# Splitting the tensor-engine transposes of embedding rows and batch sums into two 64-row halves over two PSUM banks, with regrouped vector copies

A Trainium2 kernel in raw Bass, reviewed for correctness before it was run.

## The reference

~~~python
import numpy as np
import jax
import jax.numpy as jnp
def _softmax(x, axis=-1):
    return jax.nn.softmax(x, axis=axis)
def _gelu(x):
    return jax.nn.gelu(x, approximate=True)
def _silu(x):
    return jax.nn.silu(x)
def _sigmoid(x):
    return jax.nn.sigmoid(x)
def _layernorm(x, axis=-1, eps=1e-05):
    m = jnp.mean(x, axis=axis, keepdims=True)
    v = jnp.var(x, axis=axis, keepdims=True)
    return (x - m) / jnp.sqrt(v + eps)
def _scatter_add(tgt, idx, src, axis=0):
    return tgt.at[idx].add(src)
def _segment_sum(src, seg, n):
    return jax.ops.segment_sum(src, seg, n)
kernel_name = 'mk_dlrm_tower_d1_rec_r8_ef8a60'
def setup_inputs(seed: int=0):
    np.random.seed(seed)
    _w = jnp.asarray
    def _rec_inputs():
        import jax
        import jax.numpy as jnp
        _tk = jax.random.key(seed)
        dense_ctx = jax.random.normal(jax.random.fold_in(_tk, 190), (2048, 16), jnp.float32)
        ids = jnp.stack([jax.random.randint(jax.random.fold_in(_tk, 200 + f), (2048,), 0, v, jnp.int32) for f, v in enumerate([125000, 12500, 12500, 1250, 1250, 125000, 12500, 12500, 1000, 125000, 12500, 12500, 1000, 1000, 1250, 12500, 1000, 12500, 1250, 1000, 1000, 1250, 1000, 1250, 1000, 1250, 1000, 1000, 1000, 1250, 1250, 1000])], axis=1)
        tbl_0 = 0.05 * jax.random.normal(jax.random.fold_in(_tk, 500 + 0), (125000, 64), jnp.float32)
        tbl_1 = 0.05 * jax.random.normal(jax.random.fold_in(_tk, 500 + 1), (12500, 64), jnp.float32)
        tbl_2 = 0.05 * jax.random.normal(jax.random.fold_in(_tk, 500 + 2), (12500, 64), jnp.float32)
        tbl_3 = 0.05 * jax.random.normal(jax.random.fold_in(_tk, 500 + 3), (1250, 64), jnp.float32)
        tbl_4 = 0.05 * jax.random.normal(jax.random.fold_in(_tk, 500 + 4), (1250, 64), jnp.float32)
        tbl_5 = 0.05 * jax.random.normal(jax.random.fold_in(_tk, 500 + 5), (125000, 64), jnp.float32)
        tbl_6 = 0.05 * jax.random.normal(jax.random.fold_in(_tk, 500 + 6), (12500, 64), jnp.float32)
        tbl_7 = 0.05 * jax.random.normal(jax.random.fold_in(_tk, 500 + 7), (12500, 64), jnp.float32)
        tbl_8 = 0.05 * jax.random.normal(jax.random.fold_in(_tk, 500 + 8), (1000, 64), jnp.float32)
        tbl_9 = 0.05 * jax.random.normal(jax.random.fold_in(_tk, 500 + 9), (125000, 64), jnp.float32)
        tbl_10 = 0.05 * jax.random.normal(jax.random.fold_in(_tk, 500 + 10), (12500, 64), jnp.float32)
        tbl_11 = 0.05 * jax.random.normal(jax.random.fold_in(_tk, 500 + 11), (12500, 64), jnp.float32)
        tbl_12 = 0.05 * jax.random.normal(jax.random.fold_in(_tk, 500 + 12), (1000, 64), jnp.float32)
        tbl_13 = 0.05 * jax.random.normal(jax.random.fold_in(_tk, 500 + 13), (1000, 64), jnp.float32)
        tbl_14 = 0.05 * jax.random.normal(jax.random.fold_in(_tk, 500 + 14), (1250, 64), jnp.float32)
        tbl_15 = 0.05 * jax.random.normal(jax.random.fold_in(_tk, 500 + 15), (12500, 64), jnp.float32)
        tbl_16 = 0.05 * jax.random.normal(jax.random.fold_in(_tk, 500 + 16), (1000, 64), jnp.float32)
        tbl_17 = 0.05 * jax.random.normal(jax.random.fold_in(_tk, 500 + 17), (12500, 64), jnp.float32)
        tbl_18 = 0.05 * jax.random.normal(jax.random.fold_in(_tk, 500 + 18), (1250, 64), jnp.float32)
        tbl_19 = 0.05 * jax.random.normal(jax.random.fold_in(_tk, 500 + 19), (1000, 64), jnp.float32)
        tbl_20 = 0.05 * jax.random.normal(jax.random.fold_in(_tk, 500 + 20), (1000, 64), jnp.float32)
        tbl_21 = 0.05 * jax.random.normal(jax.random.fold_in(_tk, 500 + 21), (1250, 64), jnp.float32)
        tbl_22 = 0.05 * jax.random.normal(jax.random.fold_in(_tk, 500 + 22), (1000, 64), jnp.float32)
        tbl_23 = 0.05 * jax.random.normal(jax.random.fold_in(_tk, 500 + 23), (1250, 64), jnp.float32)
        tbl_24 = 0.05 * jax.random.normal(jax.random.fold_in(_tk, 500 + 24), (1000, 64), jnp.float32)
        tbl_25 = 0.05 * jax.random.normal(jax.random.fold_in(_tk, 500 + 25), (1250, 64), jnp.float32)
        tbl_26 = 0.05 * jax.random.normal(jax.random.fold_in(_tk, 500 + 26), (1000, 64), jnp.float32)
        tbl_27 = 0.05 * jax.random.normal(jax.random.fold_in(_tk, 500 + 27), (1000, 64), jnp.float32)
        tbl_28 = 0.05 * jax.random.normal(jax.random.fold_in(_tk, 500 + 28), (1000, 64), jnp.float32)
        tbl_29 = 0.05 * jax.random.normal(jax.random.fold_in(_tk, 500 + 29), (1250, 64), jnp.float32)
        tbl_30 = 0.05 * jax.random.normal(jax.random.fold_in(_tk, 500 + 30), (1250, 64), jnp.float32)
        tbl_31 = 0.05 * jax.random.normal(jax.random.fold_in(_tk, 500 + 31), (1000, 64), jnp.float32)
        _rk = jax.random.fold_in(_tk, 7)
        W_top1 = 0.0441942 * jax.random.normal(jax.random.fold_in(_tk, 801), (512, 512), jnp.float32)
        W_top2 = 0.0441942 * jax.random.normal(jax.random.fold_in(_tk, 802), (512, 256), jnp.float32)
        W_top3 = 0.0625 * jax.random.normal(jax.random.fold_in(_tk, 803), (256, 1), jnp.float32)
        b_top1 = jnp.zeros((512,), jnp.float32)
        b_top2 = jnp.zeros((256,), jnp.float32)
        return (dense_ctx, ids, tbl_0, tbl_1, tbl_2, tbl_3, tbl_4, tbl_5, tbl_6, tbl_7, tbl_8, tbl_9, tbl_10, tbl_11, tbl_12, tbl_13, tbl_14, tbl_15, tbl_16, tbl_17, tbl_18, tbl_19, tbl_20, tbl_21, tbl_22, tbl_23, tbl_24, tbl_25, tbl_26, tbl_27, tbl_28, tbl_29, tbl_30, tbl_31, W_top1, b_top1, W_top2, b_top2, W_top3)
    dense_ctx, ids, tbl_0, tbl_1, tbl_2, tbl_3, tbl_4, tbl_5, tbl_6, tbl_7, tbl_8, tbl_9, tbl_10, tbl_11, tbl_12, tbl_13, tbl_14, tbl_15, tbl_16, tbl_17, tbl_18, tbl_19, tbl_20, tbl_21, tbl_22, tbl_23, tbl_24, tbl_25, tbl_26, tbl_27, tbl_28, tbl_29, tbl_30, tbl_31, W_top1, b_top1, W_top2, b_top2, W_top3 = _rec_inputs()
    def _L0_rec_setup():
        import jax, jax.numpy as jnp
        import numpy as np
        B, F, E = (512, 32, 64)
        P = F * (F - 1) // 2
        key = jax.random.key(seed)
        k1, k2 = jax.random.split(key)
        x = jax.random.normal(k1, (B, F, E), dtype=jnp.float32)
        kernel = jax.random.normal(k2, (E, P, E), dtype=jnp.float32) * 0.05
        return {'x': x, 'kernel': kernel}
    _L0_rec_all = _L0_rec_setup()
    _L0_rec_in = {k: v for k, v in _L0_rec_all.items() if k in ('kernel',)}
    del _L0_rec_all
    return {'dense_ctx': dense_ctx, 'ids': ids, 'tbl_0': tbl_0, 'tbl_1': tbl_1, 'tbl_2': tbl_2, 'tbl_3': tbl_3, 'tbl_4': tbl_4, 'tbl_5': tbl_5, 'tbl_6': tbl_6, 'tbl_7': tbl_7, 'tbl_8': tbl_8, 'tbl_9': tbl_9, 'tbl_10': tbl_10, 'tbl_11': tbl_11, 'tbl_12': tbl_12, 'tbl_13': tbl_13, 'tbl_14': tbl_14, 'tbl_15': tbl_15, 'tbl_16': tbl_16, 'tbl_17': tbl_17, 'tbl_18': tbl_18, 'tbl_19': tbl_19, 'tbl_20': tbl_20, 'tbl_21': tbl_21, 'tbl_22': tbl_22, 'tbl_23': tbl_23, 'tbl_24': tbl_24, 'tbl_25': tbl_25, 'tbl_26': tbl_26, 'tbl_27': tbl_27, 'tbl_28': tbl_28, 'tbl_29': tbl_29, 'tbl_30': tbl_30, 'tbl_31': tbl_31, 'W_top1': W_top1, 'b_top1': b_top1, 'W_top2': W_top2, 'b_top2': b_top2, 'W_top3': W_top3, 'L0_rec_kernel': _L0_rec_in['kernel']}
def reference(dense_ctx, ids, tbl_0, tbl_1, tbl_2, tbl_3, tbl_4, tbl_5, tbl_6, tbl_7, tbl_8, tbl_9, tbl_10, tbl_11, tbl_12, tbl_13, tbl_14, tbl_15, tbl_16, tbl_17, tbl_18, tbl_19, tbl_20, tbl_21, tbl_22, tbl_23, tbl_24, tbl_25, tbl_26, tbl_27, tbl_28, tbl_29, tbl_30, tbl_31, W_top1, b_top1, W_top2, b_top2, W_top3, L0_rec_kernel):
    import jax
    import jax.numpy as jnp
    def _L0_rec_ref(x, kernel):
        import jax, jax.numpy as jnp
        import numpy as np
        B, F, E = (512, 32, 64)
        P = F * (F - 1) // 2
        nf = x.shape[1]
        row_idx, col_idx = np.triu_indices(nf, k=1)
        p = x[:, row_idx, :]
        q = x[:, col_idx, :]
        kp = jnp.einsum('bpe,fpe,bpf->bp', p, kernel, q)
        return kp
    e = jnp.stack([tbl_0[ids[:, 0]], tbl_1[ids[:, 1]], tbl_2[ids[:, 2]], tbl_3[ids[:, 3]], tbl_4[ids[:, 4]], tbl_5[ids[:, 5]], tbl_6[ids[:, 6]], tbl_7[ids[:, 7]], tbl_8[ids[:, 8]], tbl_9[ids[:, 9]], tbl_10[ids[:, 10]], tbl_11[ids[:, 11]], tbl_12[ids[:, 12]], tbl_13[ids[:, 13]], tbl_14[ids[:, 14]], tbl_15[ids[:, 15]], tbl_16[ids[:, 16]], tbl_17[ids[:, 17]], tbl_18[ids[:, 18]], tbl_19[ids[:, 19]], tbl_20[ids[:, 20]], tbl_21[ids[:, 21]], tbl_22[ids[:, 22]], tbl_23[ids[:, 23]], tbl_24[ids[:, 24]], tbl_25[ids[:, 25]], tbl_26[ids[:, 26]], tbl_27[ids[:, 27]], tbl_28[ids[:, 28]], tbl_29[ids[:, 29]], tbl_30[ids[:, 30]], tbl_31[ids[:, 31]]], axis=1)
    z = _L0_rec_ref(e, L0_rec_kernel)
    z = z.reshape(z.shape[0], -1)
    h = jnp.concatenate([z, dense_ctx], axis=1)
    h = jnp.maximum(h @ W_top1 + b_top1, 0.0)
    h = jnp.maximum(h @ W_top2 + b_top2, 0.0)
    y = h @ W_top3
    return y
_drawn_inputs = setup_inputs
def setup_inputs(seed=0):
    import zlib
    import numpy as np
    out = dict(_drawn_inputs(seed))
    spreads = {'b_top1': (0.0, 0.1), 'b_top2': (0.0, 0.1)}
    factors = {'tbl_0': 6.413,
     'tbl_1': 5.931,
     'tbl_2': 5.79,
     'tbl_3': 5.841,
     'tbl_4': 4.74,
     'tbl_5': 6.029,
     'tbl_6': 5.631,
     'tbl_7': 5.011,
     'tbl_8': 5.646,
     'tbl_9': 5.807,
     'tbl_10': 5.564,
     'tbl_11': 5.427,
     'tbl_12': 5.258,
     'tbl_13': 5.173,
     'tbl_14': 5.735,
     'tbl_15': 5.652,
     'tbl_16': 5.334,
     'tbl_17': 5.952,
     'tbl_18': 5.013,
     'tbl_19': 5.405,
     'tbl_20': 5.226,
     'tbl_21': 5.622,
     'tbl_22': 5.976,
     'tbl_23': 5.897,
     'tbl_24': 5.938,
     'tbl_25': 5.478,
     'tbl_26': 5.614,
     'tbl_27': 5.534,
     'tbl_28': 5.855,
     'tbl_29': 5.589,
     'tbl_30': 5.66,
     'tbl_31': 6.04}
    for name, (base, spread) in spreads.items():
        noise = np.random.default_rng([zlib.crc32(name.encode()), seed]).standard_normal(out[name].shape)
        drawn = base * np.exp(spread * noise) if base else spread * noise
        out[name] = jnp.asarray(drawn.astype(out[name].dtype))
    for name, factor in factors.items():
        out[name] = (out[name] * factor).astype(out[name].dtype)
    return out
~~~

## The kernel before

This version passed the check below.

~~~python
import itertools
from contextlib import ExitStack
import concourse.bass as bass
from concourse import mybir
F32 = mybir.dt.float32
I32 = mybir.dt.int32
ALU = mybir.AluOpType
ACT = mybir.ActivationFunctionType
B, F, E = 2048, 32, 64
DENSE, H1, H2 = 16, 512, 256
P = 128
N = 512
TILES = N // P
CHUNKS = B // N
SEGMENTS = ((0, 0, 2), (0, 2, 4), (1, 0, 4), (2, 0, 4), (3, 0, 4))
PAIRS = F // 2
KEPT = 4
ROW_RING = 4
XT_RING = 22
Y_RING = 3
PRODUCT_RING = 4
BATCH_RING = 4
Z_RING = 4
SPECIALS = PAIRS // 4
BATCH_Q = tuple(range(KEPT, PAIRS))
MIXED = 4
SPECIAL_BEHIND = {5: 0, 8: 1, 12: 2}
GRAIN = 4
DVE_SHARE = (7, 4, 5, 6, 5)
BURSTS = (
    "05010 11020 22040 31010 01010 30010 42010 40010 32040 40020 34040 40010 61000 24040 32040 42030",
    "30020 43030 40020 42050 60000 30010 32000 42000 30000 50010 32351T 42440 41140 41001 51200 40000",
    "31002 40240 42130 40130 42241 41130 41130 40130 40020 40130 40140 42010 42010 42010 40040 42000T",
    "40140 42130 40130 41140 42330 41130 41230 40240 40110 40130 41100 40130 41130 40141 42001 42340",
    "41001 40230 42130 40140T 41230 41230 40130 42131 41340 41330 40130 40020 40132 40140 40230 40130",
    "40100 50200 30000T",
)
def chunk(g):
    return SEGMENTS[g][0]
def tiles(g):
    return range(SEGMENTS[g][1], SEGMENTS[g][2])
def half(g):
    return len(tiles(g)) < TILES
def columns(g):
    return slice(SEGMENTS[g][1] * P, SEGMENTS[g][2] * P)
def first_of(c):
    return min(g for g in range(len(SEGMENTS)) if chunk(g) == c)
def last_of(c):
    return max(g for g in range(len(SEGMENTS)) if chunk(g) == c)
def stored_duos():
    duos = []
    for q in range(1, PAIRS):
        duos += [("block", s, q) for s in range(q)]
        if q % 4 == 3:
            duos.append(("special", q // 4, None))
    return duos
def duo_order():
    duos = []
    for q in range(1, PAIRS):
        own = [("block", s, q) for s in range(q) if s >= KEPT or q not in BATCH_Q]
        if 1 < q < KEPT:
            own[0:2] = own[1], own[0]
        if q in SPECIAL_BEHIND:
            own.append(("special", SPECIAL_BEHIND[q], None))
        elif q == PAIRS - 1:
            own.insert(4, ("special", SPECIALS - 1, None))
        duos += own
    return duos
STORED = stored_duos()
PLACE = {duo: d for d, duo in enumerate(STORED)}
DUO = duo_order()
DUOS = len(DUO)
QUADS = DUOS // 2
Z_QUADS = P // 8
Z_BANKS = -(-QUADS // Z_QUADS)
LAST_ROWS = 2 * (QUADS - (Z_BANKS - 1) * Z_QUADS)
PIECES = [(0, 4)] + [(d, d + 8) for d in range(4, len(STORED), 8)]
LAYERS = ([(1, n, kb) for n in range(4) for kb in range(4)] + [(2, n, kb) for n in range(2) for kb in range(4)]
          + [(3, 0, kb) for kb in range(2)])
GROUPS = 7
BANK_ENDS = [min(QUADS, Z_QUADS * (kb + 1)) - 1 for kb in range(Z_BANKS)]
def top_pair(duo):
    return duo[2] if duo[0] == "block" else 4 * duo[1] + 3
def units_of(g, quad):
    pair = (2 * quad, 2 * quad + 1)
    if half(g) and all(DUO[a][0] == "block" for a in pair):
        return [("quad", g, quad)]
    return [("duo", g, a) for a in pair]
def unit_duos(unit):
    return (unit[2],) if unit[0] == "duo" else (2 * unit[2], 2 * unit[2] + 1)
def burst_order(bursts):
    units = [unit for g in range(len(SEGMENTS)) for quad in range(QUADS) for unit in units_of(g, quad)]
    pairs = [(g, q) for g in range(len(SEGMENTS)) for q in range(PAIRS)]
    steps, layers, batches, quads, towers = [], [], [], [], 0
    def take(queue, count):
        assert count <= len(queue)
        taken = queue[:count]
        del queue[:count]
        return taken
    for burst in bursts:
        duos, turns, before, fill, behind = map(int, burst[:5])
        for unit in take(units, duos):
            steps.append(unit)
            if unit[0] == "quad" or unit[2] % 2:
                quads.append((unit[1], unit_duos(unit)[-1] // 2))
        steps += take(layers, before)
        turned = take(pairs, turns)
        batches += [("batch", g, q, t) for g, q in turned if q in BATCH_Q for t in tiles(g)]
        while turned:
            g, q = turned[0]
            count = 2 if turned[1:2] == [(g, q + 1)] and (chunk(g) * PAIRS + q + 1) % XT_RING else 1
            steps.append(("turn", g, tuple(q for _, q in take(turned, count))))
        if burst[5:]:
            steps.append(("turn_batch", towers))
            towers += 1
        steps += take(batches, fill)
        steps += take(layers, behind)
        for g, quad in take(quads, len(quads)):
            if quad == (Z_BANKS - 1) * Z_QUADS:
                steps.append(("mix", g))
            steps.append(("sum", g, quad))
            if quad == QUADS - 1 and g == last_of(chunk(g)) and chunk(g) < CHUNKS - 1:
                layers += [("layer", chunk(g)) + piece for piece in LAYERS]
    assert not (units or pairs or batches or layers or quads) and towers == CHUNKS
    return steps
ORDER = burst_order(" ".join(BURSTS).split())
UNIT = [step for step in ORDER if step[0] in ("duo", "quad", "batch", "turn", "turn_batch")]
UNIT_OF = {step: g for g, step in enumerate(UNIT)}
TURN_OF = {(unit[1], q): g for g, unit in enumerate(UNIT) if unit[0] == "turn" for q in unit[2]}
DUO_UNIT = {(unit[1], a): unit for unit in UNIT if unit[0] in ("duo", "quad") for a in unit_duos(unit)}
PRODUCT = [unit for unit in UNIT if unit[0] in ("duo", "quad")]
PRODUCT_OF = {unit: n for n, unit in enumerate(PRODUCT)}
SUM_OF = {step[1:]: n for n, step in enumerate(step for step in ORDER if step[0] == "sum")}
BATCH = [unit for unit in UNIT if unit[0] == "batch"]
BATCH_OF = {unit: n for n, unit in enumerate(BATCH)}
DVE_SUMS = {unit for n, unit in enumerate(BATCH) if n % DVE_SHARE[unit[1]] == 1}
VECTOR_SUMS = list(itertools.accumulate(unit in DVE_SUMS for unit in BATCH))
def field_pair(duo, bank, half):
    kind, s, q = duo
    if kind == "block":
        return 2 * q + bank, 2 * s + half
    a, b, c, d = range(4 * s, 4 * s + 4)
    if bank:
        return (2 * b + 1, 2 * b) if half else (2 * a + 1, 2 * a)
    return (2 * c, 2 * c + 1) if half else (2 * d, 2 * d + 1)
def z_rows():
    def batch_pairs(q):
        return [(i, 2 * q + bank) for bank in range(2) for i in range(2 * KEPT)]
    rows = []
    for kb in range(Z_BANKS):
        for r in range(P):
            column_tile, s, half = r // 32, r % 32 // 2, r % 2
            quad = kb * Z_QUADS + s
            if quad < QUADS:
                duo = DUO[2 * quad + column_tile // 2]
                rows.append(tuple(sorted(field_pair(duo, column_tile % 2, half))))
            else:
                mixed = batch_pairs(BATCH_Q[column_tile]) + [4 * column_tile + i for i in range(4)]
                rows.append(mixed[r % 32 - LAST_ROWS])
    for q in BATCH_Q[MIXED:]:
        rows += batch_pairs(q)
    return rows
def dlrm_tower(nc, ids, tables, pair_kernel, dense, w1, b1, w2, b2, w3, out):
    with ExitStack() as ctx:
        def psum(name, shape):
            return ctx.enter_context(nc.psum_tensor(name, shape, F32))
        def sem(name):
            return ctx.enter_context(nc.semaphore(name))
        def sb(name, shape, dt=F32):
            return ctx.enter_context(nc.sbuf_tensor(name, shape, dt))
        kernel_sb = sb("kernel_sb", [P, len(STORED), 2 * E])
        xt = sb("xt", [P, XT_RING, N])
        special = sb("special", [P, 2, N])
        kept_rows = sb("kept_rows", [P, 2, TILES, 2 * KEPT, E])
        rows = sb("rows", [P, ROW_RING, TILES, 2, E])
        products = sb("products", [P, PRODUCT_RING, 2, N])
        batch_products = sb("batch_products", [P, BATCH_RING, 2, 2 * KEPT, E])
        z_batch = sb("z_batch", [P, TILES, 2, P])
        z_turned = sb("z_turned", [P, N])
        z_sb = sb("z_sb", [P, Z_RING, N])
        w1_sb = sb("w1_sb", [P, 4, H1])
        w2_sb = sb("w2_sb", [P, 4, H2])
        w3_sb = sb("w3_sb", [P, 2, 32])
        b1_sb = sb("b1_sb", [P, 4])
        b2_sb = sb("b2_sb", [P, 2])
        h1_sb = sb("h1_sb", [P, 4, N])
        h2_sb = sb("h2_sb", [P, 2, N])
        idx = sb("idx", [P, B // P, F], I32)
        identity = sb("identity", [P, P])
        selector = sb("selector", [P, 62])
        y_ps = [psum(f"y_ps{i}", [P, 2, N]) for i in range(Y_RING)]
        sum_ps = psum("sum_ps", [P, N])
        layer_ps = psum("layer_ps", [P, N])
        ids_landed = [sem(f"ids_landed{i}") for i in range(2)]
        kept_landed = [[sem(f"kept_landed{lane}_{q}") for q in range(KEPT)] for lane in range(2)]
        rows_landed = [[sem(f"rows_landed{lane}_{i}") for i in range(ROW_RING)] for lane in range(2)]
        identity_cleared = sem("identity_cleared")
        identity_made = sem("identity_made")
        selector_cleared = sem("selector_cleared")
        selector_made = sem("selector_made")
        z_cleared = sem("z_cleared")
        kernel_landed = [sem(f"kernel_landed{i}") for i in range(len(PIECES))]
        weights_landed = sem("weights_landed")
        dense_landed = sem("dense_landed")
        special_landed = sem("special_landed")
        unit_ready = sem("unit_ready")
        unit_done = sem("unit_done")
        quad_summed = sem("quad_summed")
        batch_summed = {"vector": sem("batch_summed_dve"), "scalar": sem("batch_summed_act")}
        mixed = sem("mixed")
        bank_kept = sem("bank_kept")
        layer_ready = sem("layer_ready")
        layer_kept = sem("layer_kept")
        out_written = sem("out_written")
        def slot_of(g, q):
            return (chunk(g) * PAIRS + q) % XT_RING
        def x_of(g, q):
            return xt[:, slot_of(g, q), columns(g)]
        def rows_of(g, q, t):
            if q < KEPT:
                return kept_rows[:, chunk(g) % 2, t, 2 * q:2 * q + 2]
            return rows[:, (q - KEPT) % ROW_RING, t]
        def lane(g):
            return int(SEGMENTS[g][1] > 0)
        def landed(g, q):
            return kept_landed[lane(g)][q] if q < KEPT else rows_landed[lane(g)][(q - KEPT) % ROW_RING]
        def landings(g, q):
            uses, own = (1, 1) if q < KEPT else ((PAIRS - KEPT) // ROW_RING, (q - KEPT) // ROW_RING + 1)
            before = sum(len(tiles(i)) for i in range(g) if lane(i) == lane(g))
            return 2 * 16 * (uses * before + own * len(tiles(g)))
        def z_of(c, kb):
            return z_sb[:, (c * Z_BANKS + kb) % Z_RING] if kb < Z_BANKS else z_turned[:]
        def batch_sums(unit):
            n = BATCH_Q.index(unit[2])
            if n < MIXED:
                return z_batch[:, unit[3], 0, 32 * n + LAST_ROWS:32 * n + LAST_ROWS + 16]
            return z_batch[:, unit[3], 1, 16 * (n - MIXED):16 * (n - MIXED) + 16]
        def half_place(a):
            return int(DUO[a][1] > DUO[a ^ 1][1])
        def product_of(g, a):
            unit = DUO_UNIT[g, a]
            first = half_place(a) * (N // 2) if unit[0] == "quad" else 0
            return PRODUCT_OF[unit] % PRODUCT_RING, slice(first, first + len(tiles(g)) * P)
        def batch_owner(unit):
            return "vector" if unit in DVE_SUMS else "scalar"
        def batches_summed(owner, upto):
            by_vector = VECTOR_SUMS[upto]
            return by_vector if owner == "vector" else upto + 1 - by_vector
        def last_batch(g, blocks):
            return max(n for n, unit in enumerate(BATCH) if unit[1] == g and unit[2] in blocks)
        def tower_bank(c, layer, n):
            if c < CHUNKS - 1 or layer == 3:
                return layer_ps[:]
            return y_ps[n // 2][:, n % 2] if layer == 1 else y_ps[2][:, n]
        def out_row(c):
            return 32 * (c % 4)
        def group(c, layer, n):
            return c * GROUPS + {1: n, 2: 4 + n, 3: 6}[layer]
        block = ctx.enter_context(nc.Block())
        @block.gpsimd
        def _(pool):
            nc.gpsimd.memset(identity[:], 0.0).then_inc(identity_cleared, 1)
            pool.wait_ge(identity_cleared, 1)
            nc.gpsimd.affine_select(out=identity[:], in_=identity[:], compare_op=ALU.not_equal, fill=1.0, base=0,
                                    pattern=[[-1, P]], channel_multiplier=1).then_inc(identity_made, 1)
            for g in range(len(SEGMENTS)):
                c, before = chunk(g), first_of(chunk(g)) - 1
                if g == 0:
                    pool.wait_ge(ids_landed[0], 16)
                elif g == first_of(1):
                    pool.wait_ge(ids_landed[1], 16)
                for q in range(PAIRS):
                    if q < KEPT and c >= 2:
                        pool.wait_ge(unit_done, max(UNIT_OF[unit] for unit in BATCH if chunk(unit[1]) == c - 2) + 1)
                    elif q >= KEPT + ROW_RING:
                        pool.wait_ge(unit_ready, TURN_OF[g, q - ROW_RING] + 1)
                    elif q >= KEPT and c:
                        pool.wait_ge(unit_ready, TURN_OF[before, q - ROW_RING + PAIRS - KEPT] + 1)
                    for h in range(2):
                        j = 2 * q + h
                        for t in tiles(g):
                            n = c * TILES + t
                            pool.indirect_dma_start(rows_of(g, q, t)[:, h, :], None, tables[j],
                                                    bass.IndirectOffsetOnAxis(ap=idx[:, n, j:j + 1], axis=0)
                                                    ).then_inc(landed(g, q), 16)
        @block.sync
        def _(sp):
            sp.dma_start(idx[:, 0:TILES], ids[:, 0:TILES]).then_inc(ids_landed[0], 16)
            for p, (lo, hi) in enumerate(PIECES):
                sp.dma_start(kernel_sb[:, lo:hi, :], pair_kernel[:, lo:hi, :]).then_inc(kernel_landed[p], 16)
                if p == 3:
                    sp.dma_start(idx[:, TILES:], ids[:, TILES:]).then_inc(ids_landed[1], 16)
            for dst, src in ((w1_sb, w1), (w2_sb, w2), (w3_sb, w3), (b1_sb, b1), (b2_sb, b2)):
                sp.dma_start(dst[:], src).then_inc(weights_landed, 16)
            def place_dense(c):
                first = c * TILES
                for m in range(4):
                    sp.dma_start(z_batch[:, :, 0, 32 * m + 32 - 4:32 * m + 32],
                                 dense[:, first:first + TILES, 4 * m:4 * m + 4]).then_inc(dense_landed, 16)
            def place_special(g, u):
                n = g * SPECIALS + u
                if n:
                    before = DUO_UNIT[(n - 1) // SPECIALS, DUO.index(("special", (n - 1) % SPECIALS, None))]
                    sp.wait_ge(unit_done, UNIT_OF[before] + 1)
                sp.wait_ge(unit_done, TURN_OF[g, 4 * u + 3] + 1)
                low, high, cols = slice(0, E), slice(E, P), columns(g)
                sp.dma_start(special[low, 1, cols], x_of(g, 4 * u)[low, :]).then_inc(special_landed, 16)
                sp.dma_start(special[high, 1, cols], x_of(g, 4 * u + 1)[low, :]).then_inc(special_landed, 16)
                sp.dma_start(special[high, 0, cols], x_of(g, 4 * u + 2)[high, :]).then_inc(special_landed, 16)
                sp.dma_start(special[low, 0, cols], x_of(g, 4 * u + 3)[high, :]).then_inc(special_landed, 16)
            def write_out(c):
                sp.wait_ge(layer_kept, group(c, 3, 0) + 1)
                row = out_row(c)
                sp.dma_start(out[:, c * N:c * N + N], z_turned[row:row + 1, :]).then_inc(out_written, 16)
            sp.wait_ge(z_cleared, 1)
            place_dense(0)
            for step in ORDER:
                if step[0] == "turn":
                    for q in step[2]:
                        if q % 4 == 3:
                            place_special(step[1], q // 4)
                elif step[0] == "mix" and step[1] == last_of(chunk(step[1])) and chunk(step[1]) < CHUNKS - 1:
                    sp.wait_ge(mixed, step[1] + 1)
                    place_dense(chunk(step[1]) + 1)
                elif step == ("layer", step[1]) + LAYERS[-1]:
                    write_out(step[1])
            write_out(CHUNKS - 1)
            sp.wait_ge(out_written, CHUNKS * 16)
        @block.tensor
        def _(pe):
            low, high = slice(0, E), slice(E, P)
            def turn(y, g, pairs):
                for n, q in enumerate(pairs):
                    pe.wait_ge(landed(g, q), landings(g, q))
                    for m, t in enumerate(tiles(g)):
                        last = nc.tensor.transpose(y[:, n, m * P:(m + 1) * P],
                                                   rows_of(g, q, t).rearrange("p h e -> p (h e)"), identity[:])
                last.then_inc(unit_ready, 1)
            def wait_for_batches(g, blocks):
                upto = last_batch(g, blocks)
                pe.wait_ge(batch_summed["scalar"], batches_summed("scalar", upto))
                if batches_summed("vector", upto):
                    pe.wait_ge(batch_summed["vector"], batches_summed("vector", upto))
            def turn_batch(y, c):
                for g in range(first_of(c), last_of(c) + 1):
                    wait_for_batches(g, BATCH_Q)
                for t in range(TILES):
                    last = nc.tensor.transpose(y[:, 0, t * P:(t + 1) * P], z_batch[:, t, 1, :], identity[:])
                last.then_inc(unit_ready, 1)
            def mix(g):
                pe.wait_ge(bank_kept, (g + 1) * Z_BANKS - 1)
                wait_for_batches(g, BATCH_Q[:MIXED])
                pe.wait_ge(dense_landed, (chunk(g) + 1) * 4 * 16)
                pe.wait_ge(z_cleared, 1)
                for t in tiles(g):
                    last = nc.tensor.matmul(sum_ps[:, t * P:(t + 1) * P], z_batch[:, t, 0, :], identity[:],
                                            start=(t == tiles(g)[0]), stop=False)
                last.then_inc(mixed, 1)
            def duo(y, g, a):
                kind, s, q = DUO[a]
                d, y = PLACE[DUO[a]], y[:, :, 0:len(tiles(g)) * P]
                if kind == "block":
                    nc.tensor.matmul(y[:, 0, :], kernel_sb[low, d, :], x_of(g, q)[low, :], start=True, stop=True)
                    last = nc.tensor.matmul(y[:, 1, :], kernel_sb[high, d, :], x_of(g, q)[high, :], start=True, stop=True)
                else:
                    nc.tensor.matmul(y[low, 0, :], kernel_sb[low, d, low], x_of(g, 4 * s + 3)[low, :], start=True, stop=True)
                    nc.tensor.matmul(y[low, 1, :], kernel_sb[high, d, low], x_of(g, 4 * s)[high, :], start=True, stop=True)
                    nc.tensor.matmul(y[high, 0, :], kernel_sb[low, d, high], x_of(g, 4 * s + 2)[low, :],
                                     start=True, stop=True)
                    last = nc.tensor.matmul(y[high, 1, :], kernel_sb[high, d, high], x_of(g, 4 * s + 1)[high, :],
                                            start=True, stop=True)
                last.then_inc(unit_ready, 1)
            def quad(y, g, number):
                for a in (2 * number, 2 * number + 1):
                    d, q, place = PLACE[DUO[a]], DUO[a][2], slice(half_place(a) * (N // 2), half_place(a) * (N // 2) + N // 2)
                    nc.tensor.matmul(y[:, 0, place], kernel_sb[low, d, :], x_of(g, q)[low, :], start=True, stop=True)
                    last = nc.tensor.matmul(y[:, 1, place], kernel_sb[high, d, :], x_of(g, q)[high, :], start=True, stop=True)
                last.then_inc(unit_ready, 1)
            def batch(y, g, q, t):
                d, samples = PLACE["block", 0, q], slice(t * P, t * P + P)
                x = xt[:, slot_of(g, q), samples]
                nc.tensor.matmul(y[:, 0, :], x[low, :],
                                 kernel_sb[low, d:d + KEPT, :].rearrange("p d f -> p (d f)"), start=True, stop=True)
                nc.tensor.matmul(y[:, 1, :], x[high, :],
                                 kernel_sb[high, d:d + KEPT, :].rearrange("p d f -> p (d f)"),
                                 start=True, stop=True).then_inc(unit_ready, 1)
            def add_up(g, quad):
                pe.wait_ge(unit_done, UNIT_OF[DUO_UNIT[g, 2 * quad + 1]] + 1)
                kb, s = quad // Z_QUADS, quad % Z_QUADS
                if s == 0 and g * Z_BANKS + kb >= 1:
                    pe.wait_ge(bank_kept, g * Z_BANKS + kb)
                last_bank = kb == Z_BANKS - 1
                for m in range(4):
                    slot, place = product_of(g, 2 * quad + m // 2)
                    last = nc.tensor.matmul(sum_ps[32 * m:32 * m + 32, columns(g)], selector[:, 30 - 2 * s:62 - 2 * s],
                                            products[:, slot, m % 2, place],
                                            start=(s == 0 and not last_bank), stop=(quad in BANK_ENDS))
                last.then_inc(quad_summed, 1)
            def layer(c, l, n, kb):
                if kb == 0 and group(c, l, n):
                    pe.wait_ge(layer_kept, group(c, l, n))
                if l == 1:
                    if n == 0 and kb == 0 and c == 0:
                        pe.wait_ge(weights_landed, 5 * 16)
                    if n == 0 and kb < Z_BANKS:
                        pe.wait_ge(bank_kept, last_of(c) * Z_BANKS + kb + 1)
                    elif n == 0:
                        pe.wait_ge(unit_done, UNIT_OF["turn_batch", c] + 1)
                    last = nc.tensor.matmul(layer_ps[:], w1_sb[:, kb, n * P:n * P + P], z_of(c, kb),
                                            start=(kb == 0), stop=(kb == 3))
                elif l == 2:
                    last = nc.tensor.matmul(layer_ps[:], w2_sb[:, kb, n * P:n * P + P], h1_sb[:, kb],
                                            start=(kb == 0), stop=(kb == 3))
                else:
                    last = nc.tensor.matmul(layer_ps[out_row(c):out_row(c) + 32], w3_sb[:, kb, :], h2_sb[:, kb],
                                            start=(kb == 0), stop=(kb == 1))
                if kb == 3 or l == 3 and kb == 1:
                    last.then_inc(layer_ready, 1)
            def last_tower(c):
                pe.wait_ge(unit_done, len(UNIT))
                pe.wait_ge(bank_kept, (last_of(c) + 1) * Z_BANKS - 1)
                early = [kb for kb in range(4) if kb != Z_BANKS - 1]
                for n in range(4):
                    for kb in early:
                        nc.tensor.matmul(tower_bank(c, 1, n), w1_sb[:, kb, n * P:n * P + P], z_of(c, kb),
                                         start=(kb == 0), stop=False)
                pe.wait_ge(bank_kept, (last_of(c) + 1) * Z_BANKS)
                for n in range(4):
                    nc.tensor.matmul(tower_bank(c, 1, n), w1_sb[:, Z_BANKS - 1, n * P:n * P + P], z_of(c, Z_BANKS - 1),
                                     start=False, stop=True).then_inc(layer_ready, 1)
                for kb in range(4):
                    pe.wait_ge(layer_kept, group(c, 1, kb) + 1)
                    for n in range(2):
                        last = nc.tensor.matmul(tower_bank(c, 2, n), w2_sb[:, kb, n * P:n * P + P], h1_sb[:, kb],
                                                start=(kb == 0), stop=(kb == 3))
                        if kb == 3:
                            last.then_inc(layer_ready, 1)
                for kb in range(2):
                    pe.wait_ge(layer_kept, group(c, 2, kb) + 1)
                    last = nc.tensor.matmul(layer_ps[out_row(c):out_row(c) + 32], w3_sb[:, kb, :], h2_sb[:, kb],
                                            start=(kb == 0), stop=(kb == 1))
                last.then_inc(layer_ready, 1)
            pe.wait_ge(identity_made, 1)
            pe.wait_ge(selector_made, 2)
            turned, pieces, g = 0, 0, 0
            for step in ORDER:
                kind = step[0]
                if kind == "sum":
                    add_up(step[1], step[2])
                    continue
                if kind == "mix":
                    mix(step[1])
                    continue
                if kind == "layer":
                    layer(*step[1:])
                    continue
                y = y_ps[g % Y_RING]
                if g >= Y_RING:
                    pe.wait_ge(unit_done, g - Y_RING + 1)
                if kind in ("duo", "quad", "batch"):
                    duos = [] if kind == "batch" else [DUO[a] for a in unit_duos(step)]
                    pairs = [step[2]] if kind == "batch" else [top_pair(of) for of in duos]
                    needed = max(TURN_OF[step[1], q] for q in pairs) + 1
                    if needed > turned:
                        turned = needed
                        pe.wait_ge(unit_done, turned)
                    place = max([PLACE[of] for of in duos] or [PLACE["block", KEPT - 1, step[2]]])
                    while pieces < len(PIECES) and PIECES[pieces][0] <= place:
                        pe.wait_ge(kernel_landed[pieces], 16)
                        pieces += 1
                if kind == "duo":
                    duo(y, *step[1:])
                elif kind == "quad":
                    quad(y, *step[1:])
                elif kind == "batch":
                    batch(y, *step[1:])
                elif kind == "turn":
                    turn(y, *step[1:])
                else:
                    turn_batch(y, step[1])
                g += 1
            last_tower(CHUNKS - 1)
        @block.scalar
        def _(act):
            def copy(dst, src):
                return nc.scalar.activation(dst, src, ACT.Copy)
            def copy_bank(g, kb):
                act.wait_ge(quad_summed, SUM_OF[g, BANK_ENDS[kb]] + 1)
                c = chunk(g)
                if c and kb == 1:
                    act.wait_ge(layer_ready, group(c - 1, 1, 3) + 1)
                copy(z_of(c, kb)[:, columns(g)], sum_ps[:, columns(g)]).then_inc(bank_kept, 1)
            def keep_layer(c, l, n):
                act.wait_ge(layer_ready, group(c, l, n) + 1)
                bank = tower_bank(c, l, n)
                if l == 1:
                    nc.scalar.activation(h1_sb[:, n], bank, ACT.Relu, bias=b1_sb[:, n:n + 1]).then_inc(layer_kept, 1)
                elif l == 2:
                    nc.scalar.activation(h2_sb[:, n], bank, ACT.Relu, bias=b2_sb[:, n:n + 1]).then_inc(layer_kept, 1)
                else:
                    row = out_row(c)
                    copy(z_turned[row:row + 32], bank[row:row + 32, :]).then_inc(layer_kept, 1)
            def sum_pair(unit, column):
                n = BATCH_OF[unit]
                if column == 0:
                    act.wait_ge(unit_done, UNIT_OF[unit] + 1)
                    if chunk(unit[1]) and unit[2:] == (BATCH_Q[0], 0):
                        act.wait_ge(mixed, unit[1])
                    if chunk(unit[1]) and unit[2:] == (BATCH_Q[MIXED], 0):
                        act.wait_ge(unit_ready, UNIT_OF["turn_batch", chunk(unit[1]) - 1] + 1)
                product = batch_products[:, n % BATCH_RING, column // 8, column % 8, :]
                last = nc.scalar.activation(product, product, ACT.Copy, accum_out=batch_sums(unit)[:, column:column + 1])
                if column == 15:
                    last.then_inc(batch_summed["scalar"], 1)
            act.wait_ge(weights_landed, 5 * 16)
            open_sums, g = [], 0
            for step in ORDER:
                kind = step[0]
                if kind == "sum" and step[2] in BANK_ENDS:
                    copy_bank(step[1], step[2] // Z_QUADS)
                elif kind == "layer" and (step[4] == 3 or step[2:] == LAYERS[-1]):
                    keep_layer(*step[1:4])
                if kind == "batch" and BATCH_OF[step] >= BATCH_RING:
                    due = [pair for pair in open_sums if BATCH_OF[pair[0]] <= BATCH_OF[step] - BATCH_RING]
                    for unit, column in due:
                        sum_pair(unit, column)
                    del open_sums[:len(due)]
                if kind == "batch" and step not in DVE_SUMS:
                    open_sums += [(step, column) for column in range(16)]
                ready = [pair for pair in open_sums if UNIT_OF[pair[0]] + 2 <= g][:GRAIN]
                for unit, column in ready:
                    sum_pair(unit, column)
                del open_sums[:len(ready)]
                if kind in ("duo", "quad", "batch", "turn", "turn_batch"):
                    g += 1
            for n in range(4):
                keep_layer(CHUNKS - 1, 1, n)
            for n in range(2):
                keep_layer(CHUNKS - 1, 2, n)
            keep_layer(CHUNKS - 1, 3, 0)
        @block.vector
        def _(dve):
            nc.vector.memset(selector[:], 0.0).then_inc(selector_cleared, 1)
            dve.wait_ge(selector_cleared, 1)
            nc.vector.memset(selector[0:E, 30:31], 1.0).then_inc(selector_made, 1)
            nc.vector.memset(selector[E:P, 31:32], 1.0).then_inc(selector_made, 1)
            nc.vector.memset(z_batch[:, :, 0, :], 0.0).then_inc(z_cleared, 1)
            def sum_batch(unit):
                dve.wait_ge(unit_done, UNIT_OF[unit] + 1)
                if chunk(unit[1]) and unit[2] < BATCH_Q[MIXED]:
                    dve.wait_ge(mixed, unit[1])
                nc.vector.tensor_reduce(batch_sums(unit),
                                        batch_products[:, BATCH_OF[unit] % BATCH_RING].rearrange("p b i e -> p (b i) e"),
                                        mybir.AxisListType.X, ALU.add).then_inc(batch_summed["vector"], 1)
            open_sums = []
            for step in ORDER:
                kind = step[0]
                if kind == "sum":
                    for unit in open_sums:
                        sum_batch(unit)
                    open_sums = []
                if kind in ("sum", "mix", "layer"):
                    continue
                g = UNIT_OF[step]
                y = y_ps[g % Y_RING]
                dve.wait_ge(unit_ready, g + 1)
                if kind in ("duo", "quad"):
                    n, duos = PRODUCT_OF[step], unit_duos(step)
                    if n >= PRODUCT_RING:
                        old = PRODUCT[n - PRODUCT_RING]
                        dve.wait_ge(quad_summed, SUM_OF[old[1], unit_duos(old)[0] // 2] + 1)
                    of, s, _ = DUO[duos[0]]
                    into, cols = products[:, n % PRODUCT_RING], columns(step[1])
                    size = len(tiles(step[1])) * P
                    if kind == "quad":
                        lower, upper = sorted(slot_of(step[1], DUO[a][1]) for a in duos)
                        by = xt[:, lower:upper + 1:upper - lower, cols].unsqueeze(1).to_broadcast([P, 2, 2, size])
                        nc.vector.tensor_tensor(into.rearrange("p b (d n) -> p b d n", d=2),
                                                y[:].rearrange("p b (d n) -> p b d n", d=2), by, ALU.mult).then_inc(unit_done, 1)
                    else:
                        if of == "block":
                            by = x_of(step[1], s).unsqueeze(1).to_broadcast([P, 2, size])
                        else:
                            dve.wait_ge(special_landed, 4 * 16 * (step[1] * SPECIALS + s + 1))
                            by = special[:, :, cols]
                        nc.vector.tensor_tensor(into[:, :, 0:size], y[:, :, 0:size], by, ALU.mult).then_inc(unit_done, 1)
                elif kind == "batch":
                    c, t = chunk(step[1]), step[3]
                    n = BATCH_OF[step]
                    if n >= BATCH_RING:
                        if BATCH[n - BATCH_RING] in open_sums:
                            sum_batch(open_sums.pop(0))
                        owner = batch_owner(BATCH[n - BATCH_RING])
                        dve.wait_ge(batch_summed[owner], batches_summed(owner, n - BATCH_RING))
                    by = kept_rows[:, c % 2, t].rearrange("p i e -> p (i e)").unsqueeze(1).to_broadcast([P, 2, N])
                    into = batch_products[:, n % BATCH_RING].rearrange("p b i e -> p b (i e)")
                    nc.vector.tensor_tensor(into, y[:], by, ALU.mult).then_inc(unit_done, 1)
                    if step in DVE_SUMS:
                        open_sums.append(step)
                elif kind == "turn":
                    pairs, size = step[2], len(tiles(step[1])) * P
                    slot = slot_of(step[1], pairs[0])
                    nc.vector.tensor_copy(xt[:, slot:slot + len(pairs), columns(step[1])],
                                          y[:, 0:len(pairs), 0:size]).then_inc(unit_done, 1)
                else:
                    if step[1]:
                        dve.wait_ge(out_written, step[1] * 16)
                    nc.vector.tensor_copy(z_turned[:], y[:, 0, :]).then_inc(unit_done, 1)
def kernel(**inputs):
    import numpy as np
    import concourse.bacc as bacc
    from concourse.bass_utils import run_bass_kernel_spmd
    pair_number = {}
    for i in range(F):
        for j in range(i + 1, F):
            pair_number[i, j] = len(pair_number)
    ids = np.ascontiguousarray(np.asarray(inputs["ids"]).reshape(B // P, P, F).transpose(1, 0, 2))
    by_pair = np.asarray(inputs["L0_rec_kernel"]).transpose(1, 0, 2)
    pair_kernel = np.empty((2, E, len(STORED), 2, E), np.float32)
    for d, duo in enumerate(STORED):
        for bank in range(2):
            for half in range(2):
                moving, by = field_pair(duo, bank, half)
                own = by_pair[pair_number[by, moving]] if by < moving else by_pair[pair_number[moving, by]].T
                pair_kernel[bank, :, d, half, :] = own
    pair_kernel = pair_kernel.reshape(P, len(STORED), 2 * E)
    pairs = len(pair_number)
    w1_rows = [pair_number[r] if isinstance(r, tuple) else pairs + r for r in z_rows()]
    w1 = np.ascontiguousarray(np.asarray(inputs["W_top1"])[w1_rows].reshape(4, P, H1).transpose(1, 0, 2))
    w2 = np.ascontiguousarray(np.asarray(inputs["W_top2"]).reshape(4, P, H2).transpose(1, 0, 2))
    w3 = np.ascontiguousarray(np.broadcast_to(np.asarray(inputs["W_top3"]).reshape(2, P).T[:, :, None], (P, 2, 32)))
    b1 = np.ascontiguousarray(np.asarray(inputs["b_top1"]).reshape(4, P).T)
    b2 = np.ascontiguousarray(np.asarray(inputs["b_top2"]).reshape(2, P).T)
    dense = np.ascontiguousarray(np.asarray(inputs["dense_ctx"]).reshape(B // P, P, DENSE).transpose(1, 0, 2))
    arrays = {"ids": ids, "pair_kernel": pair_kernel, "dense": dense, "w1": w1, "b1": b1, "w2": w2, "b2": b2, "w3": w3}
    for f in range(F):
        arrays[f"tbl_{f}"] = np.ascontiguousarray(inputs[f"tbl_{f}"])
    nc = bacc.Bacc("TRN2", target_bir_lowering=False, num_devices=1)
    ap = {n: nc.dram_tensor(n + "_dram", a.shape, mybir.dt.from_np(a.dtype), kind="ExternalInput").ap()
          for n, a in arrays.items()}
    out = nc.dram_tensor("out_dram", (1, B), F32, kind="ExternalOutput").ap()
    dlrm_tower(nc, ap["ids"], [ap[f"tbl_{f}"] for f in range(F)], ap["pair_kernel"], ap["dense"], ap["w1"], ap["b1"],
               ap["w2"], ap["b2"], ap["w3"], out)
    r = run_bass_kernel_spmd(nc, [{n + "_dram": a for n, a in arrays.items()}], core_ids=[0])
    return r.results[0]["out_dram"].reshape(B, 1)
~~~

## The change

Each 128×128 transpose in `turn` and `turn_batch` becomes two 64-row transposes. Samples 0–63 use the upper row half of the array and write bank 0 of the y tile. Samples 64–127 use the lower row half and write bank 1, so the two halves can run at the same time. The vector engine's copy out of PSUM puts the halves back in sample order through a four-index view, so `xt` and `z_turned` keep the layout every later reader expects.

~~~diff
--- before.py
+++ after.py
@@ -328,14 +328,17 @@
             sp.wait_ge(out_written, CHUNKS * 16)
         @block.tensor
         def _(pe):
             low, high = slice(0, E), slice(E, P)
+            def turn_half(into, rows_of_tile, part):
+                return nc.tensor.transpose(into, rows_of_tile[part, :], identity[part, part])
             def turn(y, g, pairs):
                 for n, q in enumerate(pairs):
                     pe.wait_ge(landed(g, q), landings(g, q))
                     for m, t in enumerate(tiles(g)):
-                        last = nc.tensor.transpose(y[:, n, m * P:(m + 1) * P],
-                                                   rows_of(g, q, t).rearrange("p h e -> p (h e)"), identity[:])
+                        x, place = rows_of(g, q, t).rearrange("p h e -> p (h e)"), (n * len(tiles(g)) + m) * E
+                        turn_half(y[:, 0, place:place + E], x, low)
+                        last = turn_half(y[:, 1, place:place + E], x, high)
                 last.then_inc(unit_ready, 1)
             def wait_for_batches(g, blocks):
                 upto = last_batch(g, blocks)
                 pe.wait_ge(batch_summed["scalar"], batches_summed("scalar", upto))
@@ -344,9 +347,10 @@
             def turn_batch(y, c):
                 for g in range(first_of(c), last_of(c) + 1):
                     wait_for_batches(g, BATCH_Q)
                 for t in range(TILES):
-                    last = nc.tensor.transpose(y[:, 0, t * P:(t + 1) * P], z_batch[:, t, 1, :], identity[:])
+                    turn_half(y[:, 0, t * E:t * E + E], z_batch[:, t, 1, :], low)
+                    last = turn_half(y[:, 1, t * E:t * E + E], z_batch[:, t, 1, :], high)
                 last.then_inc(unit_ready, 1)
             def mix(g):
                 pe.wait_ge(bank_kept, (g + 1) * Z_BANKS - 1)
                 wait_for_batches(g, BATCH_Q[:MIXED])
@@ -544,8 +548,10 @@
             dve.wait_ge(selector_cleared, 1)
             nc.vector.memset(selector[0:E, 30:31], 1.0).then_inc(selector_made, 1)
             nc.vector.memset(selector[E:P, 31:32], 1.0).then_inc(selector_made, 1)
             nc.vector.memset(z_batch[:, :, 0, :], 0.0).then_inc(z_cleared, 1)
+            def by_halves(columns_of_tiles):
+                return columns_of_tiles.rearrange("p (t b n) -> p b t n", b=2, n=E)
             def sum_batch(unit):
                 dve.wait_ge(unit_done, UNIT_OF[unit] + 1)
                 if chunk(unit[1]) and unit[2] < BATCH_Q[MIXED]:
                     dve.wait_ge(mixed, unit[1])
@@ -599,14 +605,20 @@
                         open_sums.append(step)
                 elif kind == "turn":
                     pairs, size = step[2], len(tiles(step[1])) * P
                     slot = slot_of(step[1], pairs[0])
-                    nc.vector.tensor_copy(xt[:, slot:slot + len(pairs), columns(step[1])],
-                                          y[:, 0:len(pairs), 0:size]).then_inc(unit_done, 1)
+                    into = xt[:, slot:slot + len(pairs), columns(step[1])]
+                    if len(pairs) == 1:
+                        into, turned = by_halves(into[:, 0]), y[:, :, 0:size // 2].rearrange("p b (t n) -> p b t n", n=E)
+                    else:
+                        into = into.rearrange("p s (t b n) -> p b s t n", b=2, n=E)
+                        turned = y[:, :, 0:size].rearrange("p b (s t n) -> p b s t n", s=2, n=E)
+                    nc.vector.tensor_copy(into, turned).then_inc(unit_done, 1)
                 else:
                     if step[1]:
                         dve.wait_ge(out_written, step[1] * 16)
-                    nc.vector.tensor_copy(z_turned[:], y[:, 0, :]).then_inc(unit_done, 1)
+                    nc.vector.tensor_copy(by_halves(z_turned[:]), y[:, :, 0:N // 2].rearrange("p b (t n) -> p b t n", n=E)
+                                          ).then_inc(unit_done, 1)
 def kernel(**inputs):
     import numpy as np
     import concourse.bacc as bacc
     from concourse.bass_utils import run_bass_kernel_spmd
~~~

## The check

The check is the build for the chip, then a run in the instruction-level simulator with its race detector on. The run must end, and the outputs must be finite and agree with the reference within bounds. The ways it can end:

A. it passes
B. a data race: two accesses to the same memory (SBUF, PSUM or DRAM) that nothing orders, a PSUM bank conflict among them
C. a semaphore race: a wait that different increments can meet, or an increment or clear that is not ordered with a wait and can change what the wait sees
D. deadlock or hang: instructions wait on each other for ever, whether the build finds the cycle, the simulator stops, or the run times out
E. NaN or inf turns up in an output or on the way
F. wrong values: finite, but they differ from the reference by more than the check allows
G. a read of memory that was never written or still holds another tile's data, or an access out of bounds
H. the build refuses the kernel: no space, an operand or instruction that the hardware rules do not allow, or a check of the builder such as low-precision accumulation
I. the chip stops the program with an error

## The review, before the run

**Bank use and row tiles.** `turn_half` writes `y[:, 0, …]` for `low` and `y[:, 1, …]` for `high`. Each `y_ps` is `[P, 2, N]` fp32, which is two whole banks, so the two row tiles never write one bank together. The Trainium skill's PSUM page names that as the hazard between row tiles. The block matmuls in `duo` already use this arrangement: K=64, low to bank 0, high to bank 1. Neighbouring units sit in another ring slot, and `sum_ps` and `layer_ps` have their own banks.

**Slot reuse.** A one-pair turn used to touch only bank 0 and now touches both. `pe.wait_ge(unit_done, g - Y_RING + 1)` guards the whole slot, so the wider footprint is covered.

**Completion.** Only the last high half carries `last.then_inc(unit_ready, 1)`. Matmuls complete in program order, and `duo` and the four-matmul special case already rely on this. Each unit still gives one increment of `unit_ready` and one of `unit_done`, so every threshold from `UNIT_OF` and `TURN_OF` stands.

**Transpose operands.** The input is `[64, 128]`, the identity is `identity[part, part]` (`[64, 64]`), and the output is `[128, 64]`. For `high`, data and identity both start at partition 64, and the diagonal block is still an identity. Input and output are both fp32.

**PSUM indices.** The place is `(n * len(tiles(g)) + m) * E`.
- Full segment, two pairs: the maximum is (4+3)·64 = 448, ending at 512, exactly one bank.
- Half segment, two pairs: it ends at 256, which is `size`.
- One pair: it ends at 256 (full) or 128 (half), which is `size // 2`.
- `turn_batch`: four tiles end at 256, which is `N // 2`.

The copy therefore reads exactly what was written, with no stale or unwritten columns.

**Order of elements.** PSUM is read as (b, s, t, n), where s is the pair and t the tile. The destination splits each slot's columns as (t b n), giving column 128t + 64b + n. With b=0 for samples 0–63, this restores sample order. Both sides have shape `[P, 2, 2, t, 64]`, or `[P, 2, t, 64]` for one pair. `by_halves(z_turned[:])` gives `[P, 2, 4, 64]`, matching its source.

**Other buffers.** Each copy covers the same bytes of `xt` or `z_turned` as before. Later readers still wait on `unit_done`, the vector engine's own multiplies through PE and `unit_ready`, and the special DMAs are unchanged. `rows` is released by `unit_ready`, which fires after both halves have read. `z_batch[:, t, 1, :]` is still gated by `wait_for_batches` before reading and by the `turn_batch` count before rewriting. `out_written` still protects `z_turned`.

**Least trusted place: the two-pair copy.** Its access pattern has four free dimensions. For a full segment, the slot step is 512 = 4·128, so s and t could merge to eight steps of 128. For a half segment, the destination steps are 64, 512, 128 and 1 with counts 2, 2, 2 and 64. There t spans only 256 of the 512, so nothing merges.

This case does occur: the first burst, `05010`, turns pairs (0,1) and (2,3) of segment 0. The Trainium skill's SBUF page describes an operand as a 4-D tensor layout with the partition count held apart, so four free dimensions fit. The three-dimensional limit that the skill gives for `tensor_tensor` does not apply to a single-source copy. A narrower builder limit on `tensor_copy` is the remaining risk.

**Numerics.** The data is only moved. Both halves are finite fp32, with no accumulation between transposes.

**Deadlock.** `ORDER`, the waits and the ring depths are untouched.

Chances: A 86%, B 3%, C 1%, D 1%, E 1%, F 2%, G 1%, H 4%, I 1%.

Forecast: A

## The result

The version passed the check. It also gave the right result on a Trainium2 chip.

## An earlier try

An earlier version of this change failed with a data race:

~~~text
PsumBankConflict: PSUM bank conflict (core 0): PE WRITE(y_ps0) and the earlier PE WRITE(y_ps0) both use PSUM bank 1, partitions 0-31, and nothing orders them: the earlier instruction is PE instruction #2 and engine PE is only synchronized with PE instructions through #0. PSUM collision: two Tensor Engine matmuls from different row tiles (stationary operands at SBUF partitions 64 and 0, tiling mode 64x128) write the same PSUM bank quadrant (partitions 0-127 and 0-127) without ordering. The PE array runs different row tiles of one tiling mode concurrently; on trn2 this is NRT error 1004 (PSUM_COLLISION) at 4 or more fp32 columns per matmul and silently wrong sums at 1-2 columns. Order the two with a semaphore wait, or put them on different banks. (neuron-cc's scheduler fences such pairs, in a pass concourse does not run; Tile serializes the accesses to each PSUM bank.)
Prior Instruction I-1835 :  PE Matmult out=[dt.float32@y_ps0_set+576:[[1024, 128], [1, 64]]] in=[dt.float32@identity_set+8256:[[128, 64], [1, 64]], dt.float32@kept_rows_set+262272:[[4096, 64], [1, 128]]] start_tensor_calc=True stop_tensor_calc=True is_transpose=True tile_size=(64, 128) tile_position=(64, 0) 
[cut]
~~~

From that version to this one:

~~~diff
--- before.py
+++ after.py
@@ -332,18 +332,12 @@
             def turn_half(into, rows_of_tile, part):
                 return nc.tensor.transpose(into, rows_of_tile[part, :], identity[part, part])
             def turn(y, g, pairs):
-                for q in pairs:
+                for n, q in enumerate(pairs):
                     pe.wait_ge(landed(g, q), landings(g, q))
-                for m, t in enumerate(tiles(g)):
-                    x = [rows_of(g, q, t).rearrange("p h e -> p (h e)") for q in pairs]
-                    if len(pairs) == 2:
-                        turn_half(y[:, 0, m * P:m * P + E], x[0], low)
-                        turn_half(y[:, 1, m * P + E:m * P + P], x[1], high)
-                        turn_half(y[:, 1, m * P:m * P + E], x[1], low)
-                        last = turn_half(y[:, 0, m * P + E:m * P + P], x[0], high)
-                    else:
-                        turn_half(y[:, 0, m * E:m * E + E], x[0], low)
-                        last = turn_half(y[:, 1, m * E:m * E + E], x[0], high)
+                    for m, t in enumerate(tiles(g)):
+                        x, place = rows_of(g, q, t).rearrange("p h e -> p (h e)"), (n * len(tiles(g)) + m) * E
+                        turn_half(y[:, 0, place:place + E], x, low)
+                        last = turn_half(y[:, 1, place:place + E], x, high)
                 last.then_inc(unit_ready, 1)
             def wait_for_batches(g, blocks):
                 upto = last_batch(g, blocks)
@@ -612,11 +606,12 @@
                 elif kind == "turn":
                     pairs, size = step[2], len(tiles(step[1])) * P
                     slot = slot_of(step[1], pairs[0])
-                    if len(pairs) == 2:
-                        into, turned = xt[:, slot:slot + 2, columns(step[1])], y[:, :, 0:size]
+                    into = xt[:, slot:slot + len(pairs), columns(step[1])]
+                    if len(pairs) == 1:
+                        into, turned = by_halves(into[:, 0]), y[:, :, 0:size // 2].rearrange("p b (t n) -> p b t n", n=E)
                     else:
-                        into, turned = by_halves(xt[:, slot, columns(step[1])]), y[:, :, 0:size // 2]
-                        turned = turned.rearrange("p b (t n) -> p b t n", n=E)
+                        into = into.rearrange("p s (t b n) -> p b s t n", b=2, n=E)
+                        turned = y[:, :, 0:size].rearrange("p b (s t n) -> p b s t n", s=2, n=E)
                     nc.vector.tensor_copy(into, turned).then_inc(unit_done, 1)
                 else:
                     if step[1]:
~~~

## Which parts matter

Each of these was run through the same check:

- the change without its part at lines 603 to 604 (from `nc.vector.tensor_copy(xt[:, slot:slot + len(pairs), columns(step[1])],`) of the kernel before: read memory that it had not written, or went out of bounds ("RuntimeError: Attempt to read data for psum tensor y_ps2 (id: 3) accessed memory that's partially uninitialized")
- the change without its part at lines 608 to 608 (from `nc.vector.tensor_copy(z_turned[:], y[:, 0, :]).then_inc(unit_done, 1)`) of the kernel before: gave wrong values ("output 0 (2048, 1): relative error 4.871e-01 (under 2e-2 is asked for); farthest at (1224, 0): -0.2040061503648758 for 0.03972439467906952")

## Why

**Row tiles and banks.** `turn_half` with `low` uses SBUF partitions 0–63 and with `high` uses 64–127. These are two row tiles that may run at the same time, so here no bank may receive writes from both without a wait or an explicit drain between them. In the passing version's `turn`, every low half goes to `y[:, 0, place:place + E]` and every high half to `y[:, 1, place:place + E]`. This holds for both pairs of a turn, and `turn_batch` uses the same two banks at `t * E`.

The earlier try decides this point. Its two-pair turn wrote `x[1], high` to bank 1 at columns 64–127, and its next line wrote `x[1], low` to bank 1 at columns 0–63. The columns were disjoint, yet the tool refused the pair. The earlier instruction in the message matches: `y_ps0_set+576` is 512 + 64, and its tile position is (64, 0). That layout suited the copy, because each pair had its own bank in sample order. The fix ties the bank to the row half and leaves the reordering to the copy.

**Slot reuse.** A one-pair turn now touches both banks of its slot. From the slot's second use on, `pe.wait_ge(unit_done, g - Y_RING + 1)` runs before any write and covers the whole slot. Units with other bank use therefore cannot meet a turn in flight.

**Completion.** Only the last high half increments `unit_ready`, although the low half before it ran in another row tile. `duo` already ended this way in the version that passed before, and the race detector accepted both.

**What the copy reads.** For one pair, the halves fill `size // 2` columns of each bank, and the new view reads exactly those. With the old copy put back, the simulator refused a read of `y_ps2`.

The first burst, `05010`, explains that name. Its five pairs become turns (0,1), (2,3) and (4), which are units 0, 1 and 2. Unit 2 is a one-pair turn of a half segment and makes the first use of `y_ps2`. It wrote columns 0–127 of bank 0, while the old copy reads 0–255. Units 0 and 1 wrote columns 0–255 of both banks, which is all the old copy reads, so it raises no such error there. It would only have put values in wrong columns and slots.

**Order of the samples.** The destination view `"p s (t b n) -> p b s t n"` sends element (b, s, t, n) to slot s, column 128t + 64b + n. For `z_turned`, the run with the old copy shows the other kind of failure. Bank 0 now holds 256 new columns, and the old line reads 512. The rest had been written by earlier units, so nothing was refused, and the output had a relative error of 4.871e-01. Its farthest row, 1224, is sample 200 of chunk 2. Column 200 of bank 0 now holds tile 3, sample 8, which is sample 392.

**Pattern rank.** The two-pair copy has four free dimensions. For a half segment the destination steps 64, 512, 128, 1 cannot merge. The passing build settles that it is allowed here.

**Not settled.** No run shows whether the halves overlap in time or whether the kernel is faster. A wrong identity block, such as `identity[low, low]` for the high half, was not run.

## On a chip

The version also gave the right result on a Trainium2 chip, so correctness is confirmed there as far as that run goes. Whether the two row halves really run concurrently, and what that saves, is left open: nothing shown measures it. The tool message says that two row tiles writing one bank quadrant without ordering give NRT error 1004 on trn2 for writes of 4 or more fp32 columns; these halves write 64.

## The review in hindsight

The forecast was right. The deciding step was the first paragraph: `turn_half` writes `y[:, 0, …]` for `low` and `y[:, 1, …]` for `high`, "so the two row tiles never write one bank together". That is the rule the earlier try broke.

The column ends (512, 256, 128) and the mapping 128t + 64b + n were also worked out, and the two runs with a part left out show that both mattered.

The review gave its least trust to the two-pair copy's four free dimensions, and the build accepted them. Its argument there came from a general description of operands, and it rightly kept 4% on H because no line of code closed the question. There is no real flaw in the tracing.

## What to carry to other kernels

When a full-height matmul or transpose is split into row halves, list for each half the row tile and the PSUM bank and quadrants it writes, and give each bank quadrant to one row half or put a wait or an explicit drain between them; disjoint columns do not help. Then recompute what the reader of that PSUM tile takes, for every shape of the unit. A copy left at the old width can be refused by the simulator as an unwritten read on the first use of a slot, or be read without complaint and give wrong values where the slot was filled before.
